# A full one-layer language-model tower (embedding gather, rotary attention, top-1 expert layer) written as five hand-synchronised engine programs, software-pipelined over eight sequences

A Trainium2 kernel in raw Bass, reviewed for correctness before it was run.

## The reference

~~~python
import numpy as np
import jax
import jax.numpy as jnp
def _softmax(x, axis=-1):
    return jax.nn.softmax(x, axis=axis)
def _gelu(x):
    return jax.nn.gelu(x, approximate=True)
def _silu(x):
    return jax.nn.silu(x)
def _sigmoid(x):
    return jax.nn.sigmoid(x)
def _layernorm(x, axis=-1, eps=1e-05):
    m = jnp.mean(x, axis=axis, keepdims=True)
    v = jnp.var(x, axis=axis, keepdims=True)
    return (x - m) / jnp.sqrt(v + eps)
def _scatter_add(tgt, idx, src, axis=0):
    return tgt.at[idx].add(src)
def _segment_sum(src, seg, n):
    return jax.ops.segment_sum(src, seg, n)
kernel_name = 'mk_lm_tower_d1_tok_ids1024_r4_fee1c9'
def setup_inputs(seed: int=0):
    np.random.seed(seed)
    _w = jnp.asarray
    def _rec_inputs():
        import jax
        import jax.numpy as jnp
        _rk = jax.random.key(seed)
        x = jax.random.randint(jax.random.fold_in(_rk, 1), (8, 256), 0, 31993, jnp.int32)
        return x
    x = _rec_inputs()
    def _L0_tok_setup():
        import jax, jax.numpy as jnp
        import numpy as np
        VOCAB_SIZE = 8000
        EMBED_DIM = 256
        def _trunc_normal(key, shape, lo=-3.0, hi=3.0):
            return jax.random.truncated_normal(key, lo, hi, shape, dtype=jnp.float32)
        key = jax.random.key(seed)
        k_x, k_w = jax.random.split(key)
        x = jax.random.randint(k_x, (4, 512), 0, VOCAB_SIZE, dtype=jnp.int64 if jax.config.read('jax_enable_x64') else jnp.int32)
        embeddings = _trunc_normal(k_w, (VOCAB_SIZE, EMBED_DIM))
        return {'x': x, 'embeddings': embeddings}
    _L0_tok_all = _L0_tok_setup()
    _L0_tok_in = {k: v for k, v in _L0_tok_all.items() if k in ('embeddings',)}
    del _L0_tok_all
    def _L0_attn_setup():
        import jax, jax.numpy as jnp
        import numpy as np
        N_HEADS = 16
        def _rotate_half(t):
            shp = t.shape
            t2 = t.reshape(*shp[:-1], shp[-1] // 2, 2)
            return jnp.stack((-t2[..., 1], t2[..., 0]), axis=-1).reshape(shp)
        key = jax.random.key(seed)
        k1, k2, k3 = jax.random.split(key, 3)
        B, N, D = (2, 512, 256)
        x = jax.random.normal(k1, (B, N, D), dtype=jnp.float32)
        w_qkv = jax.random.normal(k2, (D, 3 * D), dtype=jnp.float32) * D ** (-0.5)
        w_proj = jax.random.normal(k3, (D, D), dtype=jnp.float32) * D ** (-0.5)
        return {'x': x, 'w_qkv': w_qkv, 'w_proj': w_proj}
    _L0_attn_all = _L0_attn_setup()
    _L0_attn_in = {k: v for k, v in _L0_attn_all.items() if k in ('w_qkv', 'w_proj')}
    del _L0_attn_all
    def _L0_ffn_setup():
        import jax, jax.numpy as jnp
        import numpy as np
        B, S, H, E = (2, 2048, 256, 8)
        SCALE = 0.5
        key = jax.random.key(seed)
        k1, k2 = jax.random.split(key)
        x = jax.random.normal(k1, (B, S, H), dtype=jnp.float32)
        gate_w = jax.random.normal(k2, (E, H), dtype=jnp.float32) * 0.02
        coeff = SCALE * (1.0 + 0.05 * jnp.arange(E, dtype=jnp.float32))
        expert_w = coeff[:, None, None] * jnp.eye(H, dtype=jnp.float32)
        return {'x': x, 'gate_w': gate_w, 'expert_w': expert_w}
    _L0_ffn_all = _L0_ffn_setup()
    _L0_ffn_in = {k: v for k, v in _L0_ffn_all.items() if k in ('gate_w', 'expert_w')}
    del _L0_ffn_all
    return {'x': x, 'L0_tok_embeddings': _L0_tok_in['embeddings'], 'L0_attn_w_qkv': _L0_attn_in['w_qkv'], 'L0_attn_w_proj': _L0_attn_in['w_proj'], 'L0_ffn_gate_w': _L0_ffn_in['gate_w'], 'L0_ffn_expert_w': _L0_ffn_in['expert_w']}
def reference(x, L0_tok_embeddings, L0_attn_w_qkv, L0_attn_w_proj, L0_ffn_gate_w, L0_ffn_expert_w):
    import jax
    import jax.numpy as jnp
    def _L0_tok_ref(x, embeddings):
        import jax, jax.numpy as jnp
        import numpy as np
        VOCAB_SIZE = 8000
        EMBED_DIM = 256
        def _trunc_normal(key, shape, lo=-3.0, hi=3.0):
            return jax.random.truncated_normal(key, lo, hi, shape, dtype=jnp.float32)
        vocab_size = embeddings.shape[0]
        onehot = (x[..., None] == jnp.arange(vocab_size)).astype(embeddings.dtype)
        return jnp.einsum('...v,vd->...d', onehot, embeddings)
    def _L0_attn_ref(x, w_qkv, w_proj):
        import jax, jax.numpy as jnp
        import numpy as np
        N_HEADS = 16
        def _rotate_half(t):
            shp = t.shape
            t2 = t.reshape(*shp[:-1], shp[-1] // 2, 2)
            return jnp.stack((-t2[..., 1], t2[..., 0]), axis=-1).reshape(shp)
        B, N, D = x.shape
        H = N_HEADS
        hd = D // H
        qkv = x @ w_qkv
        qkv = qkv.reshape(B, N, 3, H, hd).transpose(2, 0, 3, 1, 4)
        q, k, v = (qkv[0], qkv[1], qkv[2])
        inv_freq = 1.0 / 10000.0 ** (jnp.arange(0, hd, 2, dtype=jnp.float32) / hd)
        freqs = jnp.arange(N, dtype=jnp.float32)[:, None] * inv_freq[None, :]
        sin = jnp.repeat(jnp.sin(freqs), 2, axis=-1)[None, None]
        cos = jnp.repeat(jnp.cos(freqs), 2, axis=-1)[None, None]
        q = q * cos + _rotate_half(q) * sin
        k = k * cos + _rotate_half(k) * sin
        scale = hd ** (-0.5)
        attn = jax.nn.softmax(jnp.einsum('bhqd,bhkd->bhqk', q, k) * scale, axis=-1)
        out = jnp.einsum('bhqk,bhkd->bhqd', attn, v)
        out = out.transpose(0, 2, 1, 3).reshape(B, N, D)
        return out @ w_proj
    def _L0_ffn_ref(x, gate_w, expert_w):
        import jax, jax.numpy as jnp
        import numpy as np
        B, S, H, E = (2, 2048, 256, 8)
        SCALE = 0.5
        scores = jnp.einsum('bsh,eh->bse', x, gate_w)
        chosen = jnp.argmax(scores, axis=-1)
        onehot = jax.nn.one_hot(chosen, gate_w.shape[0], dtype=x.dtype)
        expert_out = jnp.einsum('bsh,efh->bsef', x, expert_w)
        return x + jnp.einsum('bsef,bse->bsf', expert_out, onehot)
    h = _L0_tok_ref(x, L0_tok_embeddings)
    h = h + _L0_attn_ref(_layernorm(h, axis=-1), L0_attn_w_qkv, L0_attn_w_proj)
    h = h + _L0_ffn_ref(_layernorm(h, axis=-1), L0_ffn_gate_w, L0_ffn_expert_w)
    return h
_drawn_inputs = setup_inputs
def setup_inputs(seed=0):
    import zlib
    import numpy as np
    out = dict(_drawn_inputs(seed))
    spreads = {}
    factors = {}
    for name, (base, spread) in spreads.items():
        noise = np.random.default_rng([zlib.crc32(name.encode()), seed]).standard_normal(out[name].shape)
        drawn = base * np.exp(spread * noise) if base else spread * noise
        out[name] = jnp.asarray(drawn.astype(out[name].dtype))
    for name, factor in factors.items():
        out[name] = (out[name] * factor).astype(out[name].dtype)
    return out
~~~

## The kernel

A first version; none has passed the check yet.

The kernel gathers embeddings with out-of-vocabulary rows left at zero, then runs layernorm, 16-head rotary attention, an output projection and a top-1 expert layer for each of the eight sequences. Products use split float32r operands (high and low parts) to stay near fp32 accuracy, and the row maximum is folded into the transposed scores as two extra contraction rows. While sequence `b` is in its softmax and value products, the engines also prepare sequence `b + 1` (`front`) and finish sequence `b - 1` (`last`). All ordering is by explicit semaphores with monotone counts, with a runtime loop over pairs of sequences.

~~~python
from contextlib import ExitStack
import numpy as np
import concourse.bass as bass
from concourse import mybir
F32 = mybir.dt.float32
F32R = mybir.dt.float32r
I32 = mybir.dt.int32
U32 = mybir.dt.uint32
ALU = mybir.AluOpType
ACT = mybir.ActivationFunctionType
AX = mybir.AxisListType
P = 128
EPS = 1e-5
RING = 8
STRIP = 32
PARTS = 4
N_EXP = 8
def rope_tables(n, hd):
    inv = (1.0 / np.float32(10000.0) ** (np.arange(0, hd, 2, dtype=np.float32) / np.float32(hd))).astype(np.float32)
    angle = np.arange(n, dtype=np.float32)[:, None] * inv[None, :]
    cos = np.repeat(np.cos(angle), 2, axis=-1)
    sin = np.repeat(np.sin(angle), 2, axis=-1)
    sin[:, 0::2] *= -1
    both = np.stack([cos, sin], axis=1).astype(np.float32)
    return np.ascontiguousarray(both.reshape(n // P, P, 2, hd).transpose(1, 0, 2, 3))
def tower(nc, x, emb, w_qkv, w_proj, gate_w, expert_w, rope, ramp, out):
    NB, N, _ = out.shape
    V, D = emb.shape
    HD = rope.shape[3]
    NH = D // HD
    NT = N // P
    C = D // P
    PAIRS = NH // 2
    GROUPS = NH // 4
    HALF = PAIRS // 2
    SCALE = float(HD) ** -0.5
    KS = 3 * HD
    KM = KS + 2
    assert NT == 2 and C == 2 and NH == 16 and HD == 16 and NB % 2 == 0
    with ExitStack() as ctx:
        def sb(name, shape, dt=F32):
            return ctx.enter_context(nc.sbuf_tensor(name, shape, dt))
        def bank(name):
            return ctx.enter_context(nc.psum_tensor(name, [P, 512], F32))
        def sem(name):
            return ctx.enter_context(nc.semaphore(name))
        rope_sb = sb("rope_sb", [P, NT, 2, HD])
        ramp_sb = sb("ramp_sb", [P, N_EXP])
        ident = sb("ident", [P, P])
        ident_r = sb("ident_r", [P, P], F32R)
        neg_half = sb("neg_half", [P, NT])
        wqkv_h = sb("wqkv_h", [P, C, 3 * D], F32R)
        wqkv_l = sb("wqkv_l", [P, C, 3 * D], F32R)
        wp_h = sb("wp_h", [P, C, D], F32R)
        wp_l = sb("wp_l", [P, C, D], F32R)
        ew_raw = sb("ew_raw", [P, C, N_EXP * D])
        ew_h = sb("ew_h", [P, C, N_EXP * D], F32R)
        ew_l = sb("ew_l", [P, C, N_EXP * D], F32R)
        gw_raw = sb("gw_raw", [P, C, N_EXP])
        gw_h = sb("gw_h", [P, C, N_EXP], F32R)
        gw_l = sb("gw_l", [P, C, N_EXP], F32R)
        ids = sb("ids", [P, NB * NT], I32)
        h0 = sb("h0", [P, NB * NT, D])
        f_st = sb("f_st", [P, NT, 6])
        f_mv = sb("f_mv", [P, NT, 2])
        f_ve = sb("f_ve", [P, NT])
        f_rs = sb("f_rs", [P, NT])
        xn = sb("xn", [P, NT, D])
        x_h = sb("x_h", [P, C, NT, P], F32R)
        x_l = sb("x_l", [P, C, NT, P], F32R)
        rope_a = sb("rope_a", [P, NT, 2 * NH, HD])
        rope_b = sb("rope_b", [P, NT, 2 * NH, HD])
        qk = sb("qk", [P, NT, 2 * NH, HD])
        parts = sb("parts", [P, NT, 2 * NH, PARTS, HD], F32R)
        q_stack = [sb(f"q_stack{i}", [P, PAIRS, N], F32R) for i in range(2)]
        k_stack = [sb(f"k_stack{i}", [P, PAIRS, N], F32R) for i in range(2)]
        vals = [sb(f"vals{i}", [P, NT, NH, STRIP]) for i in range(2)]
        neg_max = sb("neg_max", [P, 2, NT, 2, HALF])
        max_parts = sb("max_parts", [P, 2, NT, 2, 2, HALF], F32R)
        max_rows = sb("max_rows", [4 * HALF, 2, N], F32R)
        probs = sb("probs", [P, RING, NT, N])
        wqkv_raw = probs[:, 0:3, :, :].rearrange("p r t n -> p (r t n)").rearrange("p (c n) -> p c n", c=C)
        wp_raw = probs[:, 3, :, :]
        o_t = sb("o_t", [P, GROUPS, N])
        o_rs = sb("o_rs", [P, NT, NH])
        o_n = sb("o_n", [P, NT, NH, HD])
        o_h = sb("o_h", [P, C, NT, P], F32R)
        o_l = sb("o_l", [P, C, NT, P], F32R)
        h1 = sb("h1", [P, NT, D])
        g_st = sb("g_st", [P, NT, 6])
        g_mv = sb("g_mv", [P, NT, 2])
        g_ve = sb("g_ve", [P, NT])
        g_rs = sb("g_rs", [P, NT])
        yn = sb("yn", [P, NT, D])
        y_h = sb("y_h", [P, C, NT, P], F32R)
        y_l = sb("y_l", [P, C, NT, P], F32R)
        base = sb("base", [P, NT, D])
        score = sb("score", [P, NT, N_EXP])
        top = sb("top", [P, NT, 8])
        top_at = sb("top_at", [P, NT, 8], U32)
        mask = sb("mask", [P, NT, N_EXP])
        acc = sb("acc", [P, 2, NT, D])
        res = sb("res", [P, NT, D])
        s_bank = [bank("s_bank0"), bank("s_bank1")]
        f_bank = bank("f_bank")
        t_bank = [bank("t_bank0"), bank("t_bank1")]
        o_bank = bank("o_bank")
        m_bank = [bank("m_bank0"), bank("m_bank1")]
        ids_in, rope_in, wqkv_in, wp_in, ew_in, gw_in = map(sem, "ids_in rope_in wqkv_in wp_in ew_in gw_in".split())
        gathered = [sem(f"gathered{b}") for b in range(NB)]
        h_in = sem("h_in")
        h_zero, filled, ident_ok, identr_ok = map(sem, "h_zero filled ident_ok identr_ok".split())
        wqkv_h_ok, wqkv_l_ok, wp_h_ok, wp_l_ok = map(sem, "wqkv_h_ok wqkv_l_ok wp_h_ok wp_l_ok".split())
        ew_h_ok, ew_l_ok, gw_h_ok, gw_l_ok = map(sem, "ew_h_ok ew_l_ok gw_h_ok gw_l_ok".split())
        f_stats, f_moments, f_var, f_rstd, f_normed = map(sem, "f_stats f_moments f_var f_rstd f_normed".split())
        xt_ps, xh_ok, xl_ok, v_ps, v_ok, qk_ps = map(sem, "xt_ps xh_ok xl_ok v_ps v_ok qk_ps".split())
        roped, rotated, part_h, part_d, part_l = map(sem, "roped rotated part_h part_d part_l".split())
        stack_ps, stack_ok = map(sem, "stack_ps stack_ok".split())
        s_ps, max_ok, mh_ok, ml_ok, mt_ps, mt_ok = map(sem, "s_ps max_ok mh_ok ml_ok mt_ps mt_ok".split())
        m_in = [sem("m_in0"), sem("m_in1")]
        t_ps, exp_ok, o_ps, o_ok = map(sem, "t_ps exp_ok o_ps o_ok".split())
        ot_ps, ors_ok, on_ok, ont_ps, oh_ok, ol_ok, proj_ps, h1_ok = map(
            sem, "ot_ps ors_ok on_ok ont_ps oh_ok ol_ok proj_ps h1_ok".split())
        g_stats, g_moments, g_var, g_rstd, g_normed, base_ok = map(
            sem, "g_stats g_moments g_var g_rstd g_normed base_ok".split())
        yt_ps, yh_ok, yl_ok, gate_ps, score_ok, top_ok, at_ok, mask_ok = map(
            sem, "yt_ps yh_ok yl_ok gate_ps score_ok top_ok at_ok mask_ok".split())
        exp_ps, acc_ok, res_ok, out_ok = map(sem, "expert_ps acc_ok res_ok out_ok".split())
        def steps(engine, step, post):
            step(0, True, False)
            with engine.Fori(0, (NB - 2) // 2) as i:
                step(i * 2 + 1, True, True, 1)
                step(i * 2 + 2, True, True, 0)
            step(NB - 1, False, True)
            post(NB - 1)
        def wait(engine, semaphore, value):
            if not isinstance(value, int) or value > 0:
                engine.wait_ge(semaphore, value)
        def wait_apart(engine, semaphore, value):
            engine.wait_ge(ident_ok, 1)
            wait(engine, semaphore, value)
        block = ctx.enter_context(nc.Block())
        @block.sync
        def _(sp):
            sp.dma_start(ids[:, :], x).then_inc(ids_in, 16)
            sp.dma_start(wqkv_raw, w_qkv.rearrange("(c p) n -> p c n", p=P)).then_inc(wqkv_in, 16)
            sp.dma_start(rope_sb[:, :, :, :], rope).then_inc(rope_in, 16)
            sp.dma_start(ramp_sb[:, :], ramp).then_inc(rope_in, 16)
            sp.dma_start(wp_raw, w_proj.rearrange("(c p) n -> p c n", p=P)).then_inc(wp_in, 16)
            sp.dma_start(gw_raw[:, :, :], gate_w).then_inc(gw_in, 16)
            sp.dma_start(ew_raw[:, :, :], expert_w).then_inc(ew_in, 16)
            def landed(b):
                sp.wait_ge(gathered[b], 16 * NT)
                sp.sem_inc(h_in, 1)
            def maximum(b, p):
                for u in range(2):
                    wait(sp, mt_ok, b * 2 + u + 1)
                    for par in range(2):
                        r = 64 * par + KS
                        sp.dma_start(q_stack[p][r:r + 2, HALF * u:HALF * u + HALF, :].bitcast(F32),
                                     max_rows[2 * HALF * par:2 * HALF * (par + 1), u, :].bitcast(F32)).then_inc(m_in[u], 16)
            def post(b):
                wait(sp, res_ok, b + 1)
                sp.dma_start(out[b].rearrange("(t p) d -> p t d", p=P), res[:, :, :]).then_inc(out_ok, 16)
            def step(b, front, last, p=None):
                p = b % 2 if p is None else p
                if front:
                    maximum(b + 1, 1 - p)
                if last:
                    post(b - 1)
            landed(0)
            landed(1)
            maximum(0, 0)
            for b in range(2, NB):
                landed(b)
            steps(sp, step, post)
            sp.wait_ge(out_ok, 16 * NB)
        @block.gpsimd
        def _(pool):
            g = nc.gpsimd
            g.memset(ident[:, :], 0.0).then_inc(filled, 1)
            g.memset(neg_half[:, :], -0.5).then_inc(filled, 1)
            pool.wait_ge(filled, 2)
            g.affine_select(out=ident[:, :], in_=ident[:, :], compare_op=ALU.not_equal, fill=1.0, base=0,
                            pattern=[[-1, P]], channel_multiplier=1).then_inc(ident_ok, 1)
            pool.wait_ge(ids_in, 16)
            for j in range(NB * NT):
                pool.wait_ge(h_zero, j // NT + 1)
                g.indirect_dma_start(h0[:, j, :], None, emb, bass.IndirectOffsetOnAxis(ap=ids[:, j:j + 1], axis=0),
                                     bounds_check=V - 1, oob_is_err=False).then_inc(gathered[j // NT], 16)
            def front(b):
                wait_apart(pool, f_moments, b * NT + NT)
                g.tensor_scalar(f_ve[:, :], f_mv[:, :, 1], EPS, None, ALU.add).then_inc(f_var, 1)
                wait(pool, f_var, b + 1)
                g.tensor_tensor(f_rs[:, :], f_ve[:, :], neg_half[:, :], ALU.pow).then_inc(f_rstd, 1)
                for t in range(NT):
                    wait_apart(pool, rotated, b * NT + t + 1)
                    g.tensor_copy(parts[:, t, 0:NH, 2, :], qk[:, t, 0:NH, :]).then_inc(part_d, 1)
                    g.tensor_copy(parts[:, t, NH:2 * NH, 1, :], qk[:, t, NH:2 * NH, :]).then_inc(part_d, 1)
            def post(b):
                wait_apart(pool, g_moments, b * NT + NT)
                g.tensor_scalar(g_ve[:, :], g_mv[:, :, 1], EPS, None, ALU.add).then_inc(g_var, 1)
                wait(pool, g_var, b + 1)
                g.tensor_tensor(g_rs[:, :], g_ve[:, :], neg_half[:, :], ALU.pow).then_inc(g_rstd, 1)
                wait(pool, g_normed, b * NT + NT)
                g.tensor_tensor(base[:, :, :], h1[:, :, :], yn[:, :, :], ALU.add).then_inc(base_ok, 1)
            def finish(b):
                wait(pool, acc_ok, b * 16 + 16)
                wait(pool, out_ok, b * 16)
                g.tensor_tensor(res[:, :, :], acc[:, 0, :, :], acc[:, 1, :, :], ALU.add).then_inc(res_ok, 1)
            def expert_weights():
                pool.wait_ge(gw_h_ok, 1)
                g.tensor_tensor(gw_l[:, :, :], gw_raw[:, :, :], gw_h[:, :, :].bitcast(F32), ALU.subtract).then_inc(gw_l_ok, 1)
                for k in range(8):
                    pool.wait_ge(ew_h_ok, k + 1)
                    w = slice(k % 4 * 2 * D, (k % 4 + 1) * 2 * D)
                    g.tensor_tensor(ew_l[:, k // 4, w], ew_raw[:, k // 4, w], ew_h[:, k // 4, w].bitcast(F32),
                                    ALU.subtract).then_inc(ew_l_ok, 1)
            def step(b, f, last, p=None):
                if f:
                    front(b + 1)
                if not last:
                    expert_weights()
                if last:
                    post(b - 1)
                    finish(b - 1)
            def tail(b):
                post(b)
                finish(b)
            front(0)
            steps(pool, step, tail)
        @block.tensor
        def _(pe):
            mm = nc.tensor.matmul
            tr = nc.tensor.transpose
            def product(o, xh, xl, wh, wl):
                n = 0
                for c in range(C):
                    for a, w in ((xh, wh), (xl, wh), (xh, wl)):
                        m = mm(o, a(c), w(c), start=(n == 0), stop=(n == 3 * C - 1))
                        n += 1
                return m
            def x_transpose(b):
                wait(pe, mt_ok, b * 2)
                wait(pe, f_normed, b * NT + NT)
                for c in range(C):
                    for t in range(NT):
                        k = (c * NT + t) * P
                        m = tr(f_bank[:, k:k + P], xn[:, t, c * P:(c + 1) * P], ident[:, :])
                m.then_inc(xt_ps, 1)
            def project(b):
                wait(pe, xl_ok, b + 1)
                for t in range(NT):
                    m = product(f_bank[:, t * D:(t + 1) * D], lambda c: x_h[:, c, t, :], lambda c: x_l[:, c, t, :],
                                lambda c: wqkv_h[:, c, 2 * D:3 * D], lambda c: wqkv_l[:, c, 2 * D:3 * D])
                m.then_inc(v_ps, 1)
                wait(pe, max_ok, b * NH)
                for t in range(NT):
                    product(s_bank[t][:, :], lambda c: x_h[:, c, t, :], lambda c: x_l[:, c, t, :],
                            lambda c: wqkv_h[:, c, 0:2 * D], lambda c: wqkv_l[:, c, 0:2 * D]).then_inc(qk_ps, 1)
            def stack(b, k):
                t, kind, half = k // 4, k % 4 // 2, k % 2
                if k % 4 == 0:
                    wait(pe, part_h, b * NT + t + 1)
                    wait(pe, part_d, b * 2 * NT + 2 * t + 2)
                    wait(pe, part_l, b * 2 * NT + 2 * t + 2)
                if k < 2:
                    wait(pe, roped, b * 2 * NT + 2 * NT)
                else:
                    wait(pe, stack_ok, b * 8 + k - 1)
                for j in range(HALF):
                    h = kind * NH + 2 * (half * HALF + j)
                    m = tr(s_bank[k % 2][:, j * P:(j + 1) * P].bitcast(F32R),
                           parts[:, t, h:h + 2, :, :].rearrange("p h a d -> p (h a d)"), ident_r[:, :])
                m.then_inc(stack_ps, 1)
            def scores(b, p, h):
                if h == 0:
                    wait(pe, stack_ok, b * 8 + 8)
                if h >= 2:
                    wait(pe, max_ok, b * NH + h - 1)
                r = 64 * (h % 2)
                for t in range(NT):
                    m = mm(s_bank[h % 2][:, t * N:(t + 1) * N], q_stack[p][r:r + KS, h // 2, t * P:(t + 1) * P],
                           k_stack[p][r:r + KS, h // 2, :], start=True, stop=True)
                m.then_inc(s_ps, 1)
            def max_transpose(b, u):
                if u == 0:
                    wait(pe, v_ok, b + 1)
                wait(pe, mt_ok, b * 2 + u)
                wait(pe, ml_ok, b * 2 + u + 1)
                for t in range(NT):
                    m = tr(f_bank[0:4 * HALF, t * P:(t + 1) * P].bitcast(F32R),
                           max_parts[:, u, t, :, :, :].rearrange("p a b c -> p (a b c)"), ident_r[:, :])
                m.then_inc(mt_ps, 1)
            def t_scores(b, p, h):
                if h % 8 == 0:
                    wait(pe, m_in[h // 8], b * 32 + 32)
                wait(pe, exp_ok, b * NH + h - 1)
                r = 64 * (h % 2)
                for c in range(NT):
                    m = mm(t_bank[h % 2][:, c * N:(c + 1) * N], k_stack[p][r:r + KM, h // 2, c * P:(c + 1) * P],
                           q_stack[p][r:r + KM, h // 2, :], start=True, stop=True)
                m.then_inc(t_ps, 1)
            def outputs(b, p, g):
                wait(pe, exp_ok, b * NH + 4 * g + 4)
                wait(pe, o_ok, b * GROUPS + g)
                for c in range(NT):
                    for j in range(4):
                        m = mm(o_bank[STRIP * j:STRIP * (j + 1), 0:N], vals[p][:, c, 4 * g + j, :],
                               probs[:, (4 * g + j) % RING, c, :], start=(c == 0), stop=(c == NT - 1),
                               skip_group_check=True)
                m.then_inc(o_ps, 1)
            def o_transpose(b):
                wait(pe, o_ok, b * GROUPS + GROUPS)
                wait(pe, acc_ok, b * 16)
                for t in range(NT):
                    for g in range(GROUPS):
                        m = tr(m_bank[t][:, g * P:(g + 1) * P], o_t[:, g, t * P:(t + 1) * P], ident[:, :])
                    m.then_inc(ot_ps, 1)
            def on_transpose(b):
                wait(pe, on_ok, b * NT + NT)
                for c in range(C):
                    for t in range(NT):
                        k = (c * NT + t) * P
                        m = tr(m_bank[0][:, k:k + P],
                               o_n[:, t, c * NH // C:(c + 1) * NH // C, :].rearrange("p h d -> p (h d)"), ident[:, :])
                m.then_inc(ont_ps, 1)
            def out_project(b):
                wait(pe, ol_ok, b + 1)
                for t in range(NT):
                    m = product(m_bank[1][:, t * D:(t + 1) * D], lambda c: o_h[:, c, t, :], lambda c: o_l[:, c, t, :],
                                lambda c: wp_h[:, c, :], lambda c: wp_l[:, c, :])
                m.then_inc(proj_ps, 1)
            def y_transpose(b):
                wait(pe, g_normed, b * NT + NT)
                for c in range(C):
                    for t in range(NT):
                        k = (c * NT + t) * P
                        m = tr(m_bank[0][:, k:k + P], yn[:, t, c * P:(c + 1) * P], ident[:, :])
                m.then_inc(yt_ps, 1)
            def gate(b):
                wait(pe, yl_ok, b + 1)
                for t in range(NT):
                    m = product(m_bank[1][:, t * N_EXP:(t + 1) * N_EXP], lambda c: y_h[:, c, t, :],
                                lambda c: y_l[:, c, t, :], lambda c: gw_h[:, c, :], lambda c: gw_l[:, c, :])
                m.then_inc(gate_ps, 1)
            def experts(b, n):
                u, t = n // NT, n % NT
                if n == 0:
                    wait(pe, score_ok, b + 1)
                if n >= 2:
                    wait(pe, acc_ok, b * 16 + 2 * (n - 2) + 2)
                product(m_bank[t][:, :], lambda c: y_h[:, c, t, :], lambda c: y_l[:, c, t, :],
                        lambda c: ew_h[:, c, 2 * u * D:2 * (u + 1) * D],
                        lambda c: ew_l[:, c, 2 * u * D:2 * (u + 1) * D]).then_inc(exp_ps, 1)
            def step(b, front, last, p=None):
                p = b % 2 if p is None else p
                for s in range(8):
                    t_scores(b, p, 2 * s)
                    t_scores(b, p, 2 * s + 1)
                    if front:
                        if s == 0:
                            x_transpose(b + 1)
                        if s == 1:
                            project(b + 1)
                        if s in (2, 3):
                            for k in range(4 * (s - 2), 4 * (s - 2) + 4):
                                stack(b + 1, k)
                        if s >= 4:
                            for h in range(4 * (s - 4), 4 * (s - 4) + 4):
                                scores(b + 1, 1 - p, h)
                        if s == 6:
                            max_transpose(b + 1, 0)
                    if s % 2 == 0 and s > 0:
                        outputs(b, p, s // 2 - 1)
                    if last:
                        if s == 0:
                            o_transpose(b - 1)
                        if s == 1:
                            on_transpose(b - 1)
                        if s == 2:
                            out_project(b - 1)
                        if s == 3:
                            y_transpose(b - 1)
                        if s == 4:
                            gate(b - 1)
                        if s >= 5:
                            for n in range(*((0, 2), (2, 5), (5, 8))[s - 5]):
                                experts(b - 1, n)
                outputs(b, p, 3)
                if front:
                    max_transpose(b + 1, 1)
                if not last:
                    pe.wait_ge(gw_l_ok, 1)
                    pe.wait_ge(ew_l_ok, N_EXP)
            def post(b):
                o_transpose(b)
                on_transpose(b)
                out_project(b)
                y_transpose(b)
                gate(b)
                for n in range(8):
                    experts(b, n)
            pe.wait_ge(ident_ok, 1)
            pe.wait_ge(identr_ok, 1)
            pe.wait_ge(filled, 5)
            x_transpose(0)
            pe.wait_ge(wqkv_l_ok, C)
            project(0)
            for k in range(8):
                stack(0, k)
            for h in range(NH):
                scores(0, 0, h)
                if h == 9:
                    max_transpose(0, 0)
            max_transpose(0, 1)
            pe.wait_ge(wp_l_ok, 1)
            steps(pe, step, post)
        @block.scalar
        def _(act):
            def copy(o, i):
                return nc.scalar.activation(o, i, ACT.Copy)
            def x_high(b):
                wait(act, xt_ps, b + 1)
                copy(x_h[:, :, :, :].rearrange("p c t n -> p (c t n)"), f_bank[:, :]).then_inc(xh_ok, 1)
            def values(b, p):
                wait(act, v_ps, b + 1)
                copy(vals[p][:, :, :, 0:HD], f_bank[:, :].rearrange("p (t h d) -> p t h d", t=NT, h=NH)).then_inc(v_ok, 1)
            def high(b, t):
                wait(act, rotated, b * NT + t + 1)
                copy(parts[:, t, :, 0, :], qk[:, t, :, :]).then_inc(part_h, 1)
            def stack(b, p, k):
                t, kind, half = k // 4, k % 4 // 2, k % 2
                wait(act, stack_ps, b * 8 + k + 1)
                to = (q_stack, k_stack)[kind][p]
                copy(to[:, half * HALF:(half + 1) * HALF, t * P:(t + 1) * P],
                     s_bank[k % 2][:, :].rearrange("p (j n) -> p j n", j=HALF)).then_inc(stack_ok, 1)
            def max_row(b, u):
                wait(act, mt_ps, b * 2 + u + 1)
                copy(max_rows[:, u, :], f_bank[0:4 * HALF, 0:N]).then_inc(mt_ok, 1)
            def exp(b, h):
                wait(act, t_ps, b * NH + h + 1)
                if h % 4 == 0:
                    wait(act, o_ps, b * GROUPS + h // 4 - 1)
                nc.scalar.activation(probs[:, h % RING, :, :].rearrange("p c n -> p (c n)"), t_bank[h % 2][:, :],
                                     ACT.Exp, scale=SCALE).then_inc(exp_ok, 1)
            def outputs(b, g):
                wait(act, o_ps, b * GROUPS + g + 1)
                if g == 0:
                    wait(act, ot_ps, b * NT)
                copy(o_t[:, g, :], o_bank[:, 0:N]).then_inc(o_ok, 1)
            def o_high(b):
                wait(act, ont_ps, b + 1)
                copy(o_h[:, :, :, :].rearrange("p c t n -> p (c t n)"), m_bank[0][:, :]).then_inc(oh_ok, 1)
            def y_high(b):
                wait(act, yt_ps, b + 1)
                copy(y_h[:, :, :, :].rearrange("p c t n -> p (c t n)"), m_bank[0][:, :]).then_inc(yh_ok, 1)
            def expert_weights(k):
                if k == 0:
                    act.wait_ge(ew_in, 16)
                w = slice(k % 4 * 2 * D, (k % 4 + 1) * 2 * D)
                copy(ew_h[:, k // 4, w], ew_raw[:, k // 4, w]).then_inc(ew_h_ok, 1)
            def step(b, front, last, p=None):
                p = b % 2 if p is None else p
                for s in range(8):
                    exp(b, 2 * s)
                    exp(b, 2 * s + 1)
                    if front:
                        if s == 0:
                            x_high(b + 1)
                        if s == 1:
                            values(b + 1, 1 - p)
                        if s == 2:
                            high(b + 1, 0)
                            high(b + 1, 1)
                        if s in (2, 3):
                            for k in range(4 * (s - 2), 4 * (s - 2) + 4):
                                stack(b + 1, 1 - p, k)
                        if s == 6:
                            max_row(b + 1, 0)
                    if s % 2 == 0 and s > 0:
                        outputs(b, s // 2 - 1)
                    if last:
                        if s == 1:
                            o_high(b - 1)
                        if s == 3:
                            y_high(b - 1)
                    else:
                        expert_weights(s)
                outputs(b, 3)
                if front:
                    max_row(b + 1, 1)
            def post(b):
                o_high(b)
                y_high(b)
            act.wait_ge(wqkv_in, 16)
            for c in range(C):
                copy(wqkv_h[:, c, :], wqkv_raw[:, c, :]).then_inc(wqkv_h_ok, 1)
            act.wait_ge(wp_in, 16)
            copy(wp_h[:, :, :], wp_raw).then_inc(wp_h_ok, 1)
            act.wait_ge(gw_in, 16)
            copy(gw_h[:, :, :], gw_raw[:, :, :]).then_inc(gw_h_ok, 1)
            x_high(0)
            act.wait_ge(filled, 5)
            values(0, 0)
            high(0, 0)
            high(0, 1)
            for k in range(8):
                stack(0, 0, k)
            max_row(0, 0)
            max_row(0, 1)
            steps(act, step, post)
        @block.vector
        def _(dve):
            v = nc.vector
            def norm_stats(b, src, st, mv, stats, moments):
                for t in range(NT):
                    v.bn_stats(st[:, t, :], src(t)).then_inc(stats, 1)
                for t in range(NT):
                    wait_apart(dve, stats, b * NT + t + 1)
                    v.bn_aggr(mv[:, t, :], st[:, t, :]).then_inc(moments, 1)
            def normed(src, dst, mv, rs, done):
                for t in range(NT):
                    v.tensor_scalar(dst[:, t, :], src(t), mv[:, t, 0:1], rs[:, t:t + 1],
                                    ALU.subtract, ALU.mult).then_inc(done, 1)
            def f_norm_a(b):
                wait(dve, h_in, b + 1)
                norm_stats(b, lambda t: h0[:, b * NT + t, :], f_st, f_mv, f_stats, f_moments)
            def f_norm_b(b):
                wait(dve, f_rstd, b + 1)
                normed(lambda t: h0[:, b * NT + t, :], xn, f_mv, f_rs, f_normed)
            def x_low(b):
                wait(dve, xh_ok, b + 1)
                v.tensor_tensor(x_l[:, :, :, :].rearrange("p c t n -> p (c t n)"), f_bank[:, :],
                                x_h[:, :, :, :].rearrange("p c t n -> p (c t n)").bitcast(F32),
                                ALU.subtract).then_inc(xl_ok, 1)
            def rotate(b):
                for t in range(NT):
                    wait(dve, qk_ps, b * NT + t + 1)
                    src = s_bank[t][:, :].rearrange("p (h d) -> p h d", d=HD)
                    cos = rope_sb[:, t, 0:1, :].broadcast_to([P, 2 * NH, HD])
                    v.tensor_tensor(rope_a[:, t, :, :], src, cos, ALU.mult).then_inc(roped, 1)
                    swap = s_bank[t][:, :].rearrange("p (h i two) -> p h i two", two=2, i=HD // 2)[:, :, :, ::-1]
                    sin = rope_sb[:, t, 1:2, :].broadcast_to([P, 2 * NH, HD]).rearrange("p h (i two) -> p h i two", two=2)
                    v.tensor_tensor(rope_b[:, t, :, :].rearrange("p h (i two) -> p h i two", two=2), swap, sin,
                                    ALU.mult).then_inc(roped, 1)
            def rotated_sum(b, t):
                wait(dve, roped, b * 2 * NT + 2 * t + 2)
                v.tensor_tensor(qk[:, t, :, :], rope_a[:, t, :, :], rope_b[:, t, :, :], ALU.add).then_inc(rotated, 1)
            def low(b, t):
                wait(dve, part_h, b * NT + t + 1)
                for kind, a in ((0, 1), (1, 2)):
                    hs = slice(kind * NH, (kind + 1) * NH)
                    v.tensor_tensor(parts[:, t, hs, a, :], qk[:, t, hs, :], parts[:, t, hs, 0, :].bitcast(F32),
                                    ALU.subtract).then_inc(part_l, 1)
            def maximum(b, h):
                wait(dve, s_ps, b * NH + h + 1)
                pair = h // 2
                v.tensor_reduce(neg_max[:, pair // HALF, :, h % 2, pair % HALF],
                                s_bank[h % 2][:, :].rearrange("p (t n) -> p t n", t=NT), AX.X, ALU.max,
                                negate=True).then_inc(max_ok, 1)
            def max_split(b, u):
                wait(dve, max_ok, b * NH + 8 * u + 8)
                v.tensor_copy(max_parts[:, u, :, :, 0, :], neg_max[:, u, :, :, :]).then_inc(mh_ok, 1)
                wait(dve, mh_ok, b * 2 + u + 1)
                v.tensor_tensor(max_parts[:, u, :, :, 1, :], neg_max[:, u, :, :, :],
                                max_parts[:, u, :, :, 0, :].bitcast(F32), ALU.subtract).then_inc(ml_ok, 1)
            def o_norm(b):
                for t in range(NT):
                    wait(dve, ot_ps, b * NT + t + 1)
                    v.reciprocal(o_rs[:, t, :],
                                 m_bank[t][:, :].rearrange("p (h s) -> p h s", s=STRIP)[:, :, HD]).then_inc(ors_ok, 1)
                for t in range(NT):
                    wait(dve, ors_ok, b * NT + t + 1)
                    v.tensor_tensor(o_n[:, t, :, :], m_bank[t][:, :].rearrange("p (h s) -> p h s", s=STRIP)[:, :, 0:HD],
                                    o_rs[:, t, :].rearrange("p (h o) -> p h o", o=1).broadcast_to([P, NH, HD]),
                                    ALU.mult).then_inc(on_ok, 1)
            def o_low(b):
                wait(dve, oh_ok, b + 1)
                v.tensor_tensor(o_l[:, :, :, :].rearrange("p c t n -> p (c t n)"), m_bank[0][:, :],
                                o_h[:, :, :, :].rearrange("p c t n -> p (c t n)").bitcast(F32),
                                ALU.subtract).then_inc(ol_ok, 1)
            def residual(b):
                wait(dve, proj_ps, b + 1)
                for t in range(NT):
                    v.tensor_tensor(h1[:, t, :], m_bank[1][:, t * D:(t + 1) * D], h0[:, b * NT + t, :],
                                    ALU.add).then_inc(h1_ok, 1)
                wait(dve, h1_ok, b * NT + NT)
                norm_stats(b, lambda t: h1[:, t, :], g_st, g_mv, g_stats, g_moments)
            def g_norm_b(b):
                wait(dve, g_rstd, b + 1)
                normed(lambda t: h1[:, t, :], yn, g_mv, g_rs, g_normed)
            def y_low(b):
                wait(dve, yh_ok, b + 1)
                v.tensor_tensor(y_l[:, :, :, :].rearrange("p c t n -> p (c t n)"), m_bank[0][:, :],
                                y_h[:, :, :, :].rearrange("p c t n -> p (c t n)").bitcast(F32),
                                ALU.subtract).then_inc(yl_ok, 1)
            def choose(b):
                wait(dve, gate_ps, b + 1)
                v.tensor_copy(score[:, :, :], m_bank[1][:, 0:NT * N_EXP].rearrange("p (t e) -> p t e", t=NT)).then_inc(score_ok, 1)
                wait_apart(dve, score_ok, b + 1)
                for t in range(NT):
                    v.max(top[:, t, :], score[:, t, :]).then_inc(top_ok, 1)
                for t in range(NT):
                    wait_apart(dve, top_ok, b * NT + t + 1)
                    v.max_index(top_at[:, t, :], top[:, t, :], score[:, t, :]).then_inc(at_ok, 1)
                for t in range(NT):
                    wait(dve, at_ok, b * NT + t + 1)
                    v.tensor_scalar(mask[:, t, :], ramp_sb[:, :], top_at[:, t, 0:1], None, ALU.is_equal).then_inc(mask_ok, 1)
            def select(b, n):
                u, t = n // NT, n % NT
                wait(dve, exp_ps, b * 8 + n + 1)
                if n == 0:
                    wait(dve, mask_ok, b * NT + NT)
                    wait(dve, base_ok, b + 1)
                    wait(dve, res_ok, b)
                for j in range(2):
                    e = 2 * u + j
                    y = m_bank[t][:, j * D:(j + 1) * D]
                    if u == 0 and j == 1:
                        v.tensor_scalar(acc[:, 1, t, :], y, mask[:, t, e:e + 1], None, ALU.mult).then_inc(acc_ok, 1)
                        continue
                    if u > 0:
                        wait(dve, acc_ok, b * 16 + 2 * (n - 2) + j + 1)
                    v.scalar_tensor_tensor(out=acc[:, j, t, :], in0=y, scalar=mask[:, t, e:e + 1],
                                           in1=base[:, t, :] if u == 0 else acc[:, j, t, :],
                                           op0=ALU.mult, op1=ALU.add).then_inc(acc_ok, 1)
            def step(b, front, last, p=None):
                for s in range(8):
                    if last:
                        if s == 0:
                            o_norm(b - 1)
                        if s == 1:
                            o_low(b - 1)
                        if s == 2:
                            residual(b - 1)
                        if s == 3:
                            g_norm_b(b - 1)
                            y_low(b - 1)
                        if s == 4:
                            choose(b - 1)
                    if front:
                        if s == 0:
                            f_norm_a(b + 1)
                            f_norm_b(b + 1)
                            x_low(b + 1)
                        if s == 1:
                            rotate(b + 1)
                            rotated_sum(b + 1, 0)
                            rotated_sum(b + 1, 1)
                        if s == 2:
                            low(b + 1, 0)
                            low(b + 1, 1)
                        if s >= 4:
                            for h in range(4 * (s - 4), 4 * (s - 4) + 4):
                                maximum(b + 1, h)
                            if s == 5:
                                max_split(b + 1, 0)
                            if s == 7:
                                max_split(b + 1, 1)
                    if last and s >= 5:
                        for n in range(*((0, 2), (2, 5), (5, 8))[s - 5]):
                            select(b - 1, n)
            def post(b):
                o_norm(b)
                o_low(b)
                residual(b)
                g_norm_b(b)
                y_low(b)
                choose(b)
                for n in range(8):
                    select(b, n)
            for b in range(NB):
                v.memset(h0[:, b * NT:(b + 1) * NT, :], 0.0).then_inc(h_zero, 1)
            for t in range(NT):
                v.memset(parts[:, t, :, 3, :].bitcast(F32), 0.0).then_inc(filled, 1)
            for i in range(2):
                v.memset(vals[i][:, :, :, HD:STRIP], 0.0).then_inc(h_zero, 1)
            dve.wait_ge(filled, 4)
            dve.wait_ge(h_zero, NB + 2)
            v.memset(parts[:, :, NH:2 * NH, 3, 0:2].bitcast(F32), 1.0).then_inc(filled, 1)
            for i in range(2):
                v.memset(vals[i][:, :, :, HD:HD + 1], 1.0).then_inc(filled, 1)
            dve.wait_ge(ident_ok, 1)
            v.tensor_copy(ident_r[:, :], ident[:, :]).then_inc(identr_ok, 1)
            dve.wait_ge(wqkv_h_ok, C)
            for c in range(C):
                v.tensor_tensor(wqkv_l[:, c, :], wqkv_raw[:, c, :], wqkv_h[:, c, :].bitcast(F32),
                                ALU.subtract).then_inc(wqkv_l_ok, 1)
            dve.wait_ge(rope_in, 32)
            f_norm_a(0)
            f_norm_b(0)
            x_low(0)
            rotate(0)
            rotated_sum(0, 0)
            rotated_sum(0, 1)
            low(0, 0)
            low(0, 1)
            for h in range(NH):
                maximum(0, h)
                if h % 8 == 7:
                    max_split(0, h // 8)
            dve.wait_ge(wp_h_ok, 1)
            v.tensor_tensor(wp_l[:, :, :], wp_raw, wp_h[:, :, :].bitcast(F32), ALU.subtract).then_inc(wp_l_ok, 1)
            steps(dve, step, post)
def kernel(x, L0_tok_embeddings, L0_attn_w_qkv, L0_attn_w_proj, L0_ffn_gate_w, L0_ffn_expert_w):
    import concourse.bacc as bacc
    from concourse.bass_utils import run_bass_kernel_spmd
    def rows(a):
        a = a.reshape(-1, P, *a.shape[1:])
        return np.ascontiguousarray(a.swapaxes(0, 1))
    d = L0_tok_embeddings.shape[1]
    arrays = {
        "x": rows(np.asarray(x).reshape(-1)),
        "emb": np.ascontiguousarray(L0_tok_embeddings),
        "w_qkv": np.ascontiguousarray(L0_attn_w_qkv),
        "w_proj": np.ascontiguousarray(L0_attn_w_proj),
        "gate_w": rows(np.asarray(L0_ffn_gate_w).T),
        "expert_w": rows(np.asarray(L0_ffn_expert_w).transpose(2, 0, 1).reshape(d, -1)),
        "rope": rope_tables(x.shape[1], 16),
        "ramp": np.ascontiguousarray(np.broadcast_to(np.arange(N_EXP, dtype=np.float32), (P, N_EXP))),
    }
    nc = bacc.Bacc("TRN2", target_bir_lowering=False, num_devices=1)
    args = [nc.dram_tensor(f"in_{n}", a.shape, mybir.dt.from_np(a.dtype), kind="ExternalInput").ap()
            for n, a in arrays.items()]
    out = nc.dram_tensor("out", (*x.shape, d), F32, kind="ExternalOutput").ap()
    tower(nc, *args, out)
    r = run_bass_kernel_spmd(nc, [{f"in_{n}": a for n, a in arrays.items()}], core_ids=[0])
    return r.results[0]["out"]
~~~

## The check

The check is the build for the chip, then a run in the instruction-level simulator with its race detector on. The run must end, and the outputs must be finite and agree with the reference within bounds. The ways it can end:

A. it passes
B. a data race: two accesses to the same memory (SBUF, PSUM or DRAM) that nothing orders, a PSUM bank conflict among them
C. a semaphore race: a wait that different increments can meet, or an increment or clear that is not ordered with a wait and can change what the wait sees
D. deadlock or hang: instructions wait on each other for ever, whether the build finds the cycle, the simulator stops, or the run times out
E. NaN or inf turns up in an output or on the way
F. wrong values: finite, but they differ from the reference by more than the check allows
G. a read of memory that was never written or still holds another tile's data, or an access out of bounds
H. the build refuses the kernel: no space, an operand or instruction that the hardware rules do not allow, or a check of the builder such as low-precision accumulation
I. the chip stops the program with an error

## The review, before the run

**Order of work across engines (least trusted: the s = 0, 2 and 4 slots of `step`).**
Each engine runs its program in order, so two engines that exchange results must place the two streams compatibly.
- In a slot, PE runs the `front` work first and the `last` work second. For s < 5, DVE runs `last` first and `front` second.
- Step 0 has `last=False`, so nothing conflicts there. Step 1, the first body in the loop, has both flags set.
- PE at s = 0 calls `x_transpose(2)`, which waits `f_normed` for `b * NT + NT` = 6. `o_transpose(0)` follows it.
- `f_normed` is 2 after the prologue and 4 after step 0. The missing two come from `f_norm_b(2)`.
- DVE at s = 0 of step 1 first calls `o_norm(0)`, which waits `ot_ps` ≥ 1. `f_norm_a(2)` and `f_norm_b(2)` come after it.
- `ot_ps` is raised only in `o_transpose`, which PE has not reached. PE waits for DVE and DVE waits for PE, with no third source for either count.

The same inversion appears twice more.
- s = 2: PE's `stack(b + 1, 0)` waits `part_l`. DVE's `low(b + 1, ...)` stands behind `residual(b - 1)`, which waits `proj_ps`. PE's `out_project(b - 1)` stands behind the stacks.
- s = 4: PE's `scores(b + 1, 1 - p, 2)` waits `max_ok`. DVE's `maximum(b + 1, 0)` stands behind `choose(b - 1)`, which waits `gate_ps`. PE's `gate(b - 1)` stands behind the scores.

For s ≥ 5 DVE places `select` after `maximum`, which agrees with PE.

**`filled`.** Pool raises it twice (`ident`, `neg_half`) and DVE twice (`parts`), with nothing between the two engines.
- `pool.wait_ge(filled, 2)` is meant to cover Pool's own two memsets, but DVE's two increments could meet it.
- In time, DVE first performs eight 512-element h0 memsets, so Pool's increments should come first. The order is still not enforced.
- A strict semaphore check could report this before step 1. It is the second suspicion.
- The waits for 4 and 5 are sound, because DVE raises the fifth only after seeing 4.

**PSUM banks: safe.** Eight banks are allocated and eight exist.
- `f_bank` passes through `xt_ps`, `xh_ok`, `xl_ok`, `v_ps`, `v_ok`, `mt_ps`, `mt_ok`, and each rewrite waits for the last reader.
- `s_bank` is guarded by `max_ok`, `roped` and `stack_ok`. `t_bank` waits `exp_ok` for head h − 2.
- `m_bank` rewrites follow `acc_ok`, `on_ok`, `ol_ok`, `yl_ok` and `score_ok`.
- The four strips in `o_bank` lie in different 32-partition quadrants. By the Trainium skill's "PSUM — Partial Sum Buffer", their accumulation groups are therefore independent.

**SBUF reuse: safe.**
- `probs` slots: at h = 0 the wait is `o_ps` ≥ 4b − 1, and at h = 4 it is 4b. These are exactly the groups that last read slots 0–3 and 4–7.
- The raw weights overlaid on `probs` are read before PE passes `wqkv_l_ok` and `wp_l_ok`.
- `q_stack` and `k_stack` alternate. The maximum rows arrive after `mt_ok`, which ACT raises after its stack copies.
- `res`, `acc`, `base`, `h1` and `yn` each have a wait or a transitive chain back to their last reader.

**DMA counts: safe.** `m_in[u]` gains 32 per sequence and is waited for at 32b + 32. Each `gathered[b]` receives 2 × 16. `rope_in` is waited for at its full 32.

**Space.** SBUF comes to about 205,000 bytes per partition, under the roughly 208 KiB usable. About 83 semaphores are used.

**Numerics and layout: sound.** The three-product split, the rotary sign in `rope_tables`, the ones column for the softmax sum and the zero rows for ids ≥ 8000 all match the reference.

**Build doubts, small.** These are the DMA from `[8, 256]` to `[2, 4, 256]`, the reversed slice `::-1`, `ALU.pow` on GpSimd, and the uint32 scalar in `is_equal`.

The prologue and step 0 trace through to their end. Step 1 cannot.

Chances: A 2%, B 5%, C 21%, D 60%, E 1%, F 1%, G 2%, H 7%, I 1%.

Forecast: D.

## The result

The version failed with a semaphore race.

~~~text
SemaphoreRace: DVE (I-2390) increments semaphore 116:filled from 2 to 3 and is not ordered after Pool (I-150)'s wait for it >= 2, which can be met by Pool (I-145) (incremented it to 1), Pool (I-146) (incremented it to 2) and also by Pool (I-145) (incremented it to 1) and this update: on hardware the wait may pass after either.
~~~

## The repair

A later version passed the same check. Against the failing version:

~~~diff
--- before.py
+++ after.py
@@ -109,7 +109,7 @@
         ids_in, rope_in, wqkv_in, wp_in, ew_in, gw_in = map(sem, "ids_in rope_in wqkv_in wp_in ew_in gw_in".split())
         gathered = [sem(f"gathered{b}") for b in range(NB)]
         h_in = sem("h_in")
-        h_zero, filled, ident_ok, identr_ok = map(sem, "h_zero filled ident_ok identr_ok".split())
+        h_zero, filled, pool_filled, ident_ok, identr_ok = map(sem, "h_zero filled pool_filled ident_ok identr_ok".split())
         wqkv_h_ok, wqkv_l_ok, wp_h_ok, wp_l_ok = map(sem, "wqkv_h_ok wqkv_l_ok wp_h_ok wp_l_ok".split())
         ew_h_ok, ew_l_ok, gw_h_ok, gw_l_ok = map(sem, "ew_h_ok ew_l_ok gw_h_ok gw_l_ok".split())
         f_stats, f_moments, f_var, f_rstd, f_normed = map(sem, "f_stats f_moments f_var f_rstd f_normed".split())
@@ -137,6 +137,8 @@
             if not isinstance(value, int) or value > 0:
                 engine.wait_ge(semaphore, value)
         def wait_apart(engine, semaphore, value):
+            if not isinstance(value, int):
+                value = engine.snap(engine.to_reg(value))
             engine.wait_ge(ident_ok, 1)
             wait(engine, semaphore, value)
         block = ctx.enter_context(nc.Block())
@@ -178,9 +180,9 @@
         @block.gpsimd
         def _(pool):
             g = nc.gpsimd
-            g.memset(ident[:, :], 0.0).then_inc(filled, 1)
-            g.memset(neg_half[:, :], -0.5).then_inc(filled, 1)
-            pool.wait_ge(filled, 2)
+            g.memset(ident[:, :], 0.0).then_inc(pool_filled, 1)
+            g.memset(neg_half[:, :], -0.5).then_inc(pool_filled, 1)
+            pool.wait_ge(pool_filled, 2)
             g.affine_select(out=ident[:, :], in_=ident[:, :], compare_op=ALU.not_equal, fill=1.0, base=0,
                             pattern=[[-1, P]], channel_multiplier=1).then_inc(ident_ok, 1)
             pool.wait_ge(ids_in, 16)
@@ -358,6 +360,20 @@
                 for s in range(8):
                     t_scores(b, p, 2 * s)
                     t_scores(b, p, 2 * s + 1)
+                    if last:
+                        if s == 0:
+                            o_transpose(b - 1)
+                        if s == 1:
+                            on_transpose(b - 1)
+                        if s == 2:
+                            out_project(b - 1)
+                        if s == 3:
+                            y_transpose(b - 1)
+                        if s == 4:
+                            gate(b - 1)
+                        if s >= 5:
+                            for n in range(*((0, 2), (2, 5), (5, 8))[s - 5]):
+                                experts(b - 1, n)
                     if front:
                         if s == 0:
                             x_transpose(b + 1)
@@ -373,20 +389,6 @@
                             max_transpose(b + 1, 0)
                     if s % 2 == 0 and s > 0:
                         outputs(b, p, s // 2 - 1)
-                    if last:
-                        if s == 0:
-                            o_transpose(b - 1)
-                        if s == 1:
-                            on_transpose(b - 1)
-                        if s == 2:
-                            out_project(b - 1)
-                        if s == 3:
-                            y_transpose(b - 1)
-                        if s == 4:
-                            gate(b - 1)
-                        if s >= 5:
-                            for n in range(*((0, 2), (2, 5), (5, 8))[s - 5]):
-                                experts(b - 1, n)
                 outputs(b, p, 3)
                 if front:
                     max_transpose(b + 1, 1)
@@ -403,7 +405,7 @@
                     experts(b, n)
             pe.wait_ge(ident_ok, 1)
             pe.wait_ge(identr_ok, 1)
-            pe.wait_ge(filled, 5)
+            pe.wait_ge(filled, NT + 3)
             x_transpose(0)
             pe.wait_ge(wqkv_l_ok, C)
             project(0)
@@ -465,6 +467,13 @@
                 for s in range(8):
                     exp(b, 2 * s)
                     exp(b, 2 * s + 1)
+                    if last:
+                        if s == 1:
+                            o_high(b - 1)
+                        if s == 3:
+                            y_high(b - 1)
+                    else:
+                        expert_weights(s)
                     if front:
                         if s == 0:
                             x_high(b + 1)
@@ -480,13 +489,6 @@
                             max_row(b + 1, 0)
                     if s % 2 == 0 and s > 0:
                         outputs(b, s // 2 - 1)
-                    if last:
-                        if s == 1:
-                            o_high(b - 1)
-                        if s == 3:
-                            y_high(b - 1)
-                    else:
-                        expert_weights(s)
                 outputs(b, 3)
                 if front:
                     max_row(b + 1, 1)
@@ -501,7 +503,7 @@
             act.wait_ge(gw_in, 16)
             copy(gw_h[:, :, :], gw_raw[:, :, :]).then_inc(gw_h_ok, 1)
             x_high(0)
-            act.wait_ge(filled, 5)
+            act.wait_ge(filled, NT + 3)
             values(0, 0)
             high(0, 0)
             high(0, 1)
@@ -639,6 +641,9 @@
                             y_low(b - 1)
                         if s == 4:
                             choose(b - 1)
+                        if s >= 5:
+                            for n in range(*((0, 2), (2, 5), (5, 8))[s - 5]):
+                                select(b - 1, n)
                     if front:
                         if s == 0:
                             f_norm_a(b + 1)
@@ -658,9 +663,6 @@
                                 max_split(b + 1, 0)
                             if s == 7:
                                 max_split(b + 1, 1)
-                    if last and s >= 5:
-                        for n in range(*((0, 2), (2, 5), (5, 8))[s - 5]):
-                            select(b - 1, n)
             def post(b):
                 o_norm(b)
                 o_low(b)
@@ -676,7 +678,7 @@
                 v.memset(parts[:, t, :, 3, :].bitcast(F32), 0.0).then_inc(filled, 1)
             for i in range(2):
                 v.memset(vals[i][:, :, :, HD:STRIP], 0.0).then_inc(h_zero, 1)
-            dve.wait_ge(filled, 4)
+            dve.wait_ge(filled, NT)
             dve.wait_ge(h_zero, NB + 2)
             v.memset(parts[:, :, NH:2 * NH, 3, 0:2].bitcast(F32), 1.0).then_inc(filled, 1)
             for i in range(2):
~~~

## Which parts matter

Each of these was run through the same check:

- the repair without its part at lines 468 to 489 (from `if front:`) of the failing version: passed the check
- the repair without its part at lines 376 to 406 (from `if last:`) of the failing version: failed with a data race ("PsumBankConflict: PSUM bank conflict (core 0): PE WRITE(m_bank0) and the earlier DVE READ(m_bank0) both use PSUM bank 6, partitions 0-31, and nothing orders them: the earlier instruction is DVE instruction #105 and engine PE is only synchronized with DVE instructions through #104. Two engines may not access one 2048-byte PSUM bank within the same 32-partition quadrant at the same time, reads included and whether or not their bytes overlap (here partitions 0-127 on DVE and 0-127 on PE): the bank is one single-ported RAM per partition and the hardware does")
- the repair without its part at lines 504 to 642 (from `act.wait_ge(filled, 5)`) of the failing version: deadlocked ("DeadlockException: Deadlock detected! / simulate(): machine quiescent with 19 timeline(s) still parked — deadlock: /   core 0 I-101: parked on SemWait { wait: SyncWait { sync_type: semaphore, id: 151, ant_name: Some("mt_ok"), wait_mode: sem_ge_reg, wait_value: None, wait_reg: Some("SP_tmp_98") }, receive_overhead_ns: 0 }")
- the repair without its part at lines 661 to 679 (from `if last and s >= 5:`) of the failing version: deadlocked ("DeadlockException: Deadlock detected! / simulate(): machine quiescent with 8 timeline(s) still parked — deadlock: /   core 0 I-1923: parked on SemWait { wait: SyncWait { sync_type: semaphore, id: 133, ant_name: Some("xt_ps"), wait_mode: sem_ge_imm, wait_value: Some(1), wait_reg: None }, receive_overhead_ns: 8 }")
- only the part of the repair at lines 112 to 140 (from `h_zero, filled, ident_ok, identr_ok = map(sem, "h_zero filled ident_ok`) of the failing version: failed with a semaphore race, as before
- only the part of the repair at lines 376 to 406 (from `if last:`) of the failing version: failed with a semaphore race, as before

## Why

**The fault.** Pool and DVE raise one semaphore, and Pool waits on it for a count meant to stand for Pool's own work.

- Pool: `g.memset(ident[:, :], 0.0).then_inc(filled, 1)`, then the same on `neg_half`, then `pool.wait_ge(filled, 2)`.
- DVE: `v.memset(parts[:, t, :, 3, :].bitcast(F32), 0.0).then_inc(filled, 1)`, run NT = 2 times.

Before those two memsets DVE runs only its eight h0 memsets, and it waits on nothing. So no edge puts its increments after Pool's wait.

**How the message comes about.** In the simulated run both Pool increments came first and `filled` stood at 2. DVE's first `parts` memset took it from 2 to 3. The detector asks which sets of increments could meet the wait. I-145 and I-146 can, and so can I-145 with DVE's update. In the second case the wait passes while the `neg_half` memset is unfinished. Simulated timing does not excuse this. All of it lies in the prologue, before any `step`.

**What cures it.** Pool's two memsets and its wait move to a new semaphore, `pool_filled`. Only Pool raises it, and only those two increments can make 2. This is a cure, not a silencing.

`dve.wait_ge(filled, NT)` must go with it. The old value 4 counted Pool's two. The run without the part at 661 to 679 kept the 4 and deadlocked with a wait for `xt_ps` at 1 parked. In code order, DVE's two `parts` memsets bring `filled` to 2. DVE then stops at its wait for 4, and the next increments of `filled` stand after that wait. PE waits for 5 before `x_transpose(0)`, and ACT's `x_high(0)` waits for `xt_ps`. That part also leaves the selects in twice, but a stop at `xt_ps` 1 is in the prologue, so the 4 explains it.

`NT + 3` on PE and ACT is still 5. The meaning has changed: the total was 7 and is now 5, so the wait now covers the two ones-column memsets of `vals` as well.

**What has nothing to do with the race.**

- The ACT exchange: the repair passed without it.
- The `snap` in `wait_apart`: with only that part and the declaration of `pool_filled`, the race stayed, because Pool still used `filled`. Whether `snap` is needed for anything else was not run.
- The PE and DVE reorderings. They lie in `step`, after the prologue. With only the part at 376 to 406, which takes out PE's old copy of the `last` work without placing the new one, the race stayed; no run had only the DVE part.

**What the reorderings are for.** By code order the failing version also cannot finish step 1. PE places `x_transpose(2)`, which waits for `f_normed` ≥ 6, before `o_transpose(0)`. DVE places `o_norm(0)`, which waits for `ot_ps`, before `f_norm_b(2)`. The repair puts `last` before `front` on PE. DVE's selects move too, since with PE's `experts` now before `scores`, expert n = 4 would wait on a select standing behind `maximum`.

No run isolates this. Without 376 to 406, PE keeps both copies of the `last` work, which explains the bank conflict on `m_bank0`. Without 504 to 642, the selects of every step are gone, which explains that deadlock. A version with only the semaphore split and `NT` was not run. It should lose the race and then stop in step 1.

## On a chip

The count alone would let the wait pass early on a chip too, but harm looks unlikely. DVE's increments follow eight memsets of 512 elements, and by the Trainium skill's "GPSIMD Engine Reference" each core works on its own 16 partitions in turn, so the in-place `affine_select` follows that core's own share of the `ident` memset. In the set the message names, `ident` is already complete and `neg_half` is what is outstanding; its first reader, the `pow` in `front(0)`, stands behind the gathers and the waits for DVE's statistics. The page gives the order of a core's work; it does not say that a core's writes have landed before its next instruction reads them, so the wait is still needed. This rests on the code and that page; no chip run is shown.

## The review in hindsight

The review named the cause but chose another letter. Under `filled` it found both writers, the wait for 2 and the missing order, and called it "the second suspicion".

Its sentence "In time, DVE first performs eight 512-element h0 memsets, so Pool's increments should come first" was right about the simulated run, where Pool's two increments did come first. It has no bearing on the check, though. The detector asks whether an increment that is not ordered after the wait could help to meet it in place of an intended one, and the next sentence, "The order is still not enforced", had already answered that.

The slip was in ranking. The deadlock was placed in step 1 while the shared count is in the prologue, so a run reaches the race first even if both faults are real. The review noted that a strict check "could report this before step 1", yet gave D 60% and C 21%.

The engine-order trace agrees with the repair's reordering, though no run confirms it.

One smaller point: "The waits for 4 and 5 are sound" holds for the counts, but the review does not mention the total of 7. The fifth increment is the `parts` ones memset, so the two `vals` memsets were covered only through later DVE counts.

## What to carry to other kernels

When two engines raise one semaphore, list every increment that could be counted at each wait; if the wait can be met by the intended set and also by one that leaves out an intended increment, and nothing orders that one after the wait, the detector reports a race, even when the simulated run made the intended order. Give each producer its own semaphore, and recount every other wait on the old one: here a wait left at 4 turned the race into a deadlock. When several faults are found, place them in execution order before forecasting which shows first.
